# A change to a kernel

A Trainium2 kernel in raw Bass. Each change is traced through the code before it is run; then its result is given, and at the end why.

## The inputs

From the reference program:

~~~python
kernel_name = 'mk_recurrent_d1_jaxref_r2_9564ea'
_drawn_inputs = setup_inputs
def setup_inputs(seed: int=0):
    np.random.seed(seed)
    _w = jnp.asarray
    def _L0_attn_setup():
        import jax, jax.numpy as jnp
        import numpy as np
        D_MODEL = 1024
        N_HEADS = 16
        HEAD_DIM = D_MODEL // N_HEADS
        SCALE = HEAD_DIM ** (-0.5)
        key = jax.random.key(seed)
        ks = jax.random.split(key, 9)
        B, L, D = (4, 2048, D_MODEL)
        s = 1.0 / np.sqrt(D)
        inp = {'x': jax.random.normal(ks[0], (B, L, D), dtype=jnp.float32)}
        inp['Wq'] = jax.random.normal(ks[1], (D, D), dtype=jnp.float32) * s
        inp['bq'] = jnp.zeros((D,), dtype=jnp.float32)
        inp['Wk'] = jax.random.normal(ks[2], (D, D), dtype=jnp.float32) * s
        inp['bk'] = jnp.zeros((D,), dtype=jnp.float32)
        inp['Wv'] = jax.random.normal(ks[3], (D, D), dtype=jnp.float32) * s
        inp['bv'] = jnp.zeros((D,), dtype=jnp.float32)
        inp['Wo'] = jax.random.normal(ks[4], (D, D), dtype=jnp.float32) * s
        inp['bo'] = jnp.zeros((D,), dtype=jnp.float32)
        return inp
    _L0_attn_in = _L0_attn_setup()
    def _L0_ffn_setup():
        import jax, jax.numpy as jnp
        import numpy as np
        E = 8
        K = 2
        CAP = 256
        H = 1024
        F = 4096
        key = jax.random.key(seed)
        ks = jax.random.split(key, 6)
        inp = {'hidden_states': jax.random.normal(ks[0], (2, 512, H), jnp.float32), 'router_w': jax.random.normal(ks[1], (E, H), jnp.float32) * (0.01 / np.sqrt(H)), 'w1': jax.random.normal(ks[2], (F, H), jnp.float32) * (1.0 / np.sqrt(H)), 'b1': jax.random.normal(ks[3], (F,), jnp.float32) * 0.01, 'w2': jax.random.normal(ks[4], (H, F), jnp.float32) * (1.0 / np.sqrt(F)), 'b2': jax.random.normal(ks[5], (H,), jnp.float32) * 0.01}
        return inp
    _L0_ffn_in = _L0_ffn_setup()
    _d = {'L0_attn_x': _L0_attn_in['x'], 'L0_attn_Wq': _L0_attn_in['Wq'], 'L0_attn_bq': _L0_attn_in['bq'], 'L0_attn_Wk': _L0_attn_in['Wk'], 'L0_attn_bk': _L0_attn_in['bk'], 'L0_attn_Wv': _L0_attn_in['Wv'], 'L0_attn_bv': _L0_attn_in['bv'], 'L0_attn_Wo': _L0_attn_in['Wo'], 'L0_attn_bo': _L0_attn_in['bo'], 'L0_ffn_router_w': _L0_ffn_in['router_w'], 'L0_ffn_w1': _L0_ffn_in['w1'], 'L0_ffn_b1': _L0_ffn_in['b1'], 'L0_ffn_w2': _L0_ffn_in['w2'], 'L0_ffn_b2': _L0_ffn_in['b2']}
    _x0 = _d['L0_attn_x']
    _d['L0_attn_x'] = jax.random.normal(jax.random.fold_in(jax.random.key(seed), 1), (4, 1024, 1024), dtype=_x0.dtype)
    del _x0
    return _d
def setup_inputs(seed=0):
    import zlib
    import numpy as np
    out = dict(_drawn_inputs(seed))
    spreads = {'L0_attn_bq': (0.0, 0.432),
     'L0_attn_bk': (0.0, 0.333),
     'L0_attn_bv': (0.0, 0.1),
     'L0_attn_bo': (0.0, 2.0)}
    factors = {'L0_ffn_b1': 8.0, 'L0_ffn_b2': 8.0}
    for name, (base, spread) in spreads.items():
        noise = np.random.default_rng([zlib.crc32(name.encode()), seed]).standard_normal(out[name].shape)
        drawn = base * np.exp(spread * noise) if base else spread * noise
        out[name] = jnp.asarray(drawn.astype(out[name].dtype))
    for name, factor in factors.items():
        out[name] = (out[name] * factor).astype(out[name].dtype)
    return out
~~~

## The kernel

This version passes the check below. Parts that the changes do not touch are left out, as marked.

~~~python
from contextlib import ExitStack
import numpy as np
import concourse.bass as bass
from concourse import mybir
F32 = mybir.dt.float32
F16 = mybir.dt.float16
I32 = mybir.dt.int32
U32 = mybir.dt.uint32
ALU = mybir.AluOpType
ACT = mybir.ActivationFunctionType
AX = mybir.AxisListType
ds = bass.ds
P = 128
TOKENS, D, F = 4096, 1024, 4096
SEQ = 1024
EXPERTS, TOPK, CAPACITY = 8, 2, 256
# ... lines 17 to 19 left out
TILES = TOKENS // P
TOKEN_BLOCKS = TOKENS // 512
SEQ_TILES = SEQ // P
CH = D // P
SLOTS = EXPERTS * CAPACITY
SLOT_TILES = SLOTS // P
BLOCK = 512
BLOCKS = SLOTS // BLOCK
WIDE = SLOTS + P
GF = 256
FT = GF // P
# ... lines 31 to 38 left out
class Chain:
    def __init__(self, eng, sem, base=0):
        self.eng, self.sem, self.base, self.n = eng, sem, base, 0
    def step(self, ins):
        ins.then_inc(self.sem, 1)
        self.n += 1
    def wait(self):
        self.eng.wait_ge(self.sem, self.base + self.n)
    def link(self, ins):
        self.step(ins)
        self.wait()
def apart(eng):
    eng.nop(nofuse=True)
def build(nc, x, x_t, w_kv, router, w_groups, b_k, b_v, b_q, b_o, b_1, b_2, out):
    kvs_dram = nc.dram_tensor("kvs_dram", (CH, P, WIDE), F32, kind="Internal").ap()
    s_dram = nc.dram_tensor("s_dram", (SLOT_TILES, P, D), F32, kind="Internal").ap()
    meta_dram = nc.dram_tensor("meta_dram", (SLOTS, 2), I32, kind="Internal").ap()
    x_tiles = x.rearrange("(t p) d -> t p d", p=P)
    win_dram = kvs_dram.rearrange("c p s -> p c s")
    with ExitStack() as ctx:
        def sb(name, shape, dt):
            return ctx.enter_context(nc.sbuf_tensor(name, shape, dt))
        def sem(name):
            return ctx.enter_context(nc.semaphore(name))
# ... lines 63 to 68 left out
        def part(at, n):
            return arena_b[:, at * 1024:at * 1024 + n * 1024]
        x_in = [part(u, 1) for u in range(2)]
        x_hl = [part(2 + u, 1).bitcast(F16).rearrange("p (h d) -> p h d", h=2) for u in range(2)]
        xT = [part(4 + u, 1).bitcast(F16).rearrange("p (h c t) -> p h c t", h=2, c=CH) for u in range(2)]
        k_raw, k_exp, v_raw = part(6, 1), part(7, 1), part(8, 1)
        kv_hl = part(9, 1).bitcast(F16).rearrange("p (h e) -> p h e", h=2)
        window = [part(10 + u, 1).rearrange("p (c s) -> p c s", c=CH) for u in range(2)]
        bk_row, bv_row = part(12, 1), part(13, 1)
# ... lines 78 to 85 left out
        def table(at, name_dims, **dims):
            n = int(np.prod(list(dims.values())))
            at += 1024 * CH
            return xnT_f[:, at:at + n].rearrange(name_dims, **dims)
        N4 = TOPK * EXPERTS * TILES
        by_choice = dict(k=TOPK, e=EXPERTS, t=TILES)
# ... lines 92 to 94 left out
        run_mask = table(3 * N4, "p (a t) -> p a t", a=TOPK * EXPERTS, t=TILES)
        top_v = table(4 * N4, "p (t e) -> p t e", t=TILES, e=EXPERTS)
        top_i = table(4 * N4 + 256, "p (t e) -> p t e", t=TILES, e=EXPERTS).bitcast(U32)
        chosen = xnT_f[:, 1024 * CH + 4 * N4 + 512:1024 * CH + 4 * N4 + 768].bitcast(F16)\
            .rearrange("p (k e t) -> p k e t", **by_choice)
        sums_x = table(4 * N4 + 768, "p (t e) -> p t e", t=TILES, e=EXPERTS + 1)
        iota_i = xnT_f[:, 1024 * CH + 4 * N4 + 1100:1024 * CH + 4 * N4 + 1100 + P].bitcast(I32)
        ones_f = xnT_f[:, 1024 * CH + 4 * N4 + 1300:1024 * CH + 4 * N4 + 1300 + P]
        top_f = table(4 * N4 + 1500, "p (k t) -> p k t", k=TOPK, t=TILES)
# ... lines 104 to 115 stand in the diff
        before = sb("before", [P, P], F16)
        ones = sb("ones", [P, P], F16)
        iota = sb("iota", [P, P], F32)
        select = [sb(f"select{u}", [P, 2, P], F16) for u in range(2)]
        upto = [sb(f"upto{u}", [P, P], F16) for u in range(2)]
        rw_f = sb("rw_f", [P, CH, EXPERTS + 1], F32)
        rw_sum = sb("rw_sum", [P, EXPERTS], F32)
        logits = sb("logits", [P, TILES, EXPERTS], F32)
        bq_c = sb("bq_c", [P, CH], F32)
        b1_c = sb("b1_c", [P, F // P], F32)
# ... lines 126 to 133 left out
        keep = sb("keep", [P, TOPK, TILES], F32)
        prob = sb("prob", [P, TOPK, TILES], F32)
# ... lines 136 to 142 left out
        loops_f = sb("loops_f", [P, 2], F32)
        loops_i = sb("loops_i", [P, 2], I32)
        meta = sb("meta", [P, TILES, 2], I32)
        meta_s = sb("meta_s", [P, SLOT_TILES, 2], I32)
        go_on = sb("go_on", [P, TILES + 2], F32)
        carry = sb("carry", [P, CH], F32)
# ... lines 149 to 159 stand in the diff
        scaled, probs_ready = sem("scaled"), sem("probs_ready")
        chosen_ready, places_ready = sem("chosen_ready"), sem("places_ready")
        kept_ready, ranks_ready = sem("kept_ready"), sem("ranks_ready")
        tables_ready, meta_ready = sem("tables_ready"), sem("meta_ready")
        meta_filled, meta_stored, meta_loaded = sem("meta_filled"), sem("meta_stored"), sem("meta_loaded")
        rows_loaded = sem("rows_loaded")
        kx_loaded = [sem(f"kx_loaded{u}") for u in range(2)]
        stats_ready, var_ready, var_eps, rstd_ready = (sem(n) for n in ("stats_ready", "var_ready", "var_eps", "rstd_ready"))
        kx_ready, kxhi_ready, kxlo_ready = sem("kx_ready"), sem("kxhi_ready"), sem("kxlo_ready")
        stage_done, stage_dve, stage_act = sem("stage_done"), sem("stage_dve"), sem("stage_act")
        proj_done, proj_read = sem("proj_done"), sem("proj_read")
        kexp_ready, phik_ready = sem("kexp_ready"), sem("phik_ready")
        kv_ready, kvhi_ready, kvlo_ready = sem("kv_ready"), sem("kvhi_ready"), sem("kvlo_ready")
        win_ready, win_stored = sem("win_ready"), sem("win_stored")
        tail_stored = sem("tail_stored")
        sums_done, sums_stored = sem("sums_done"), sem("sums_stored")
        w_loaded = [sem(f"w_loaded{u}") for u in range(2)]
        whi_ready, wlo_ready = sem("whi_ready"), sem("wlo_ready")
        kvq_loaded = [sem(f"kvq_loaded{f}") for f in range(FT)]
        up_done, up_read = sem("up_done"), sem("up_read")
        hhi_ready, hlo_ready = sem("hhi_ready"), sem("hlo_ready")
        phi_ready, ctx_ready = sem("phi_ready"), sem("ctx_ready")
# ... lines 182 to 195 stand in the diff
            copy(xT[u][:, s // 2, c, :], both[:, :, 0, :])
# ... lines 197 to 214 stand in the diff
            def piece(g, q):
                sp.dma_start(stage[q % 2][:, :], w_groups[g, :, q, :]).then_inc(w_loaded[q % 2], 16)
            sp.wait_ge(wkv_ready, 2 * CH)
            for q in range(2):
                piece(0, q)
            sp.wait_ge(tables_ready, 1)
            pairs = sp.value_load(loops_i[0:1, 0:1], min_val=1, max_val=TILES // 2)
            with sp.Fori(0, pairs) as g:
                for u in range(2):
# ... lines 224 to 226 left out
                    sp.dma_start(x_in[u], x_tiles[(t + 2) % TILES]).then_inc(kx_loaded[u], 16)
                    at = sp.value_load(start_i[0:1, ds(t, 1)], min_val=0, max_val=SLOTS)
                    sp.wait_ge(win_ready, t + 2)
                    sp.wait_ge(win_stored, 16 * t + 32)
                    apart(sp)
                    sp.dma_start(win_dram[:, :, ds(at, P)], window[u]).then_inc(win_stored, 16)
            last = 2 * pairs
            at = sp.value_load(start_i[0:1, ds(last, 1)], min_val=0, max_val=SLOTS)
            sp.wait_ge(win_ready, last + 2)
            sp.wait_ge(win_stored, 16 * last + 32)
            apart(sp)
            sp.dma_start(win_dram[:, :, ds(at, P)], window[0]).then_inc(win_stored, 16)
            sp.wait_ge(win_stored, 16 * last + 48)
# ... lines 240 to 242 left out
            with sp.Fori(0, tails) as n:
                at = nc.s_assert_within(kept + n * P, 0, SLOTS)
                sp.wait_ge(tail_stored, 16 * n + 16)
                apart(sp)
                sp.dma_start(win_dram[:, :, ds(at, P)], window[0]).then_inc(tail_stored, 16)
            sp.wait_ge(tail_stored, 16 * tails + 16)
# ... lines 249 to 257 left out
            def group_steps(grp, attention):
                for j in range(BLOCKS):
                    if attention:
                        for f in range(FT):
                            sp.wait_ge(ctx_ready, FT * (BLOCKS * grp + j - 1) + f + 1 + FT)
                            sp.dma_start(kvq[f], kvs_dram[FT * grp + f, :, j * BLOCK:(j + 1) * BLOCK])\
# ... lines 264 to 270 left out
                for v in range(2):
                    copy_rows(2 * g + v)
                    group_steps(ATT_GROUPS + 2 * g + v, False)
            copy_rows(FFN_GROUPS - 2)
            copy_rows(FFN_GROUPS - 1)
# ... lines 276 to 287 stand in the diff
            nc.gpsimd.memset(ones[:, :], 1.0)
            nc.gpsimd.memset(ones_f, 1.0)
            nc.gpsimd.memset(rw_f[:, :, EXPERTS:EXPERTS + 1], 1.0)
            nc.gpsimd.memset(eps_c[:, :], EPS)
            nc.gpsimd.memset(power_c[:, :], -0.5)
# ... lines 293 to 298 left out
            nc.gpsimd.iota(iota_i, [[1, P]], base=0, channel_multiplier=0)
            nc.gpsimd.iota(meta[:, :, 0], [[P, TILES]], base=0, channel_multiplier=1)
            nc.gpsimd.memset(meta_s[:, :, 0], NO_ROW)
            nc.gpsimd.memset(meta_s[:, :, 1], 0)
            ch.link(nc.gpsimd.memset(ident[:, :], 0.0))
# ... lines 304 to 311 left out
            for u in range(2):
                last = nc.gpsimd.tensor_copy(select[u][:, 0, :], ident[:, :])
            last.then_inc(const_ready, 1)
            pool.dma_start(meta_dram.rearrange("(t p) c -> p t c", p=P), meta_s[:, :, :]).then_inc(meta_filled, 16)
            def reciprocal_deviation(u, n):
                pool.wait_ge(var_ready, n)
                nc.gpsimd.tensor_tensor(var[u][:, :], mv[u][:, 1:2], eps_c[:, :], ALU.add).then_inc(var_eps, 1)
# ... lines 319 to 328 left out
            pool.wait_ge(rows_loaded, 48)
            for b in range(SLOT_TILES):
                ins = nc.gpsimd.tensor_copy(acc[:, b, :], bias_row[:, :])
                if b % BLOCKS == BLOCKS - 1:
                    ins.then_inc(acc_ready, 1)
            pool.wait_ge(meta_ready, 1)
            pool.wait_ge(meta_filled, 16)
            for t in range(TILES):
                pool.indirect_dma_start(
                    meta_dram, bass.IndirectOffsetOnAxis(ap=slot_i[:, t:t + 1].bitcast(U32), axis=0), meta[:, t, :], None,
                    bounds_check=SLOTS - 1, oob_is_err=False).then_inc(meta_stored, 16)
            pool.wait_ge(meta_stored, 16 * TILES)
            pool.dma_start(meta_s[:, :, :], meta_dram.rearrange("(t p) c -> p t c", p=P)).then_inc(meta_loaded, 16)
            pool.wait_ge(acc_ready, BLOCKS)
            pool.dma_start(bias_row[:, :], b_2.to_broadcast((P, D))).then_inc(b2_loaded, 16)
            pool.wait_ge(b2_loaded, 16)
            ATT_STEPS = ATT_GROUPS * BLOCKS
            for b in range(BLOCKS):
                pool.wait_ge(down_added, 4 + 8 * (ATT_STEPS - BLOCKS + b + 1))
                rows = slice(b * (BLOCK // P), (b + 1) * (BLOCK // P))
                pool.dma_start(s_dram[rows].rearrange("t p e -> p t e"), acc[:, rows, :]).then_inc(s_stored, 16)
                pool.wait_ge(s_stored, 16 * (b + 1))
                for st in range(b * (BLOCK // P), (b + 1) * (BLOCK // P)):
# ... lines 352 to 377 stand in the diff
            for b in range(TOKEN_BLOCKS):
                act.wait_ge(scores_done, b + 1)
                if b >= 2:
                    act.wait_ge(logits_done, b - 1)
                nc.scalar.activation(by_expert[b % 2][0:EXPERTS + 1, :], scores(b % 2), ACT.Copy).then_inc(scores_read, 1)
                high_wkv(b)
            for u in range(2):
                act.wait_ge(kx_ready, u + 1)
                nc.scalar.activation(x_hl[u][:, HI, :], x_in[u], ACT.Copy, scale=XS).then_inc(kxhi_ready, 1)
            for q in range(CH, 2 * CH):
                high_wkv(q)
            def copy(dst, src):
                return nc.scalar.activation(dst, src, ACT.Copy)
            for s in (0, 2):
                act.wait_ge(stage_done, s + 1)
                read_selected(copy, 0, s, 2, slice(0, P), stage_act)
            act.wait_ge(tables_ready, 1)
            pairs = act.value_load(loops_i[0:1, 0:1], min_val=1, max_val=TILES // 2)
            with act.Fori(0, pairs) as g:
                for u in range(2):
                    t = 2 * g + u
                    def exp_k(half):
                        act.wait_ge(proj_read, 4 + 4 * t + half + 1)
                        act.wait_ge(kv_ready, 2 * t + half + 1)
# ... lines 402 to 405 left out
                    at = act.value_load(start_i[0:1, ds(t + 2, 1)], min_val=0, max_val=SLOTS)
                    for s in (0, 2):
                        act.wait_ge(stage_done, 5 * t + 4 + 1 + s + 1)
                        apart(act)
                        read_selected(copy, 1 - u, s, 2 + (u + 1 + s) % 2, ds(at, P), stage_act)
# ... lines 411 to 413 left out
                    nc.scalar.activation(x_hl[u][:, HI, :], x_in[u], ACT.Copy, scale=XS).then_inc(kxhi_ready, 1)
                    for half in range(2):
                        act.wait_ge(kv_ready, 2 + 2 * t + half + 1)
                        e = slice(half * BLOCK, (half + 1) * BLOCK)
                        nc.scalar.activation(kv_hl[:, HI, e], v_raw[:, e], ACT.Copy, scale=KVS).then_inc(kvhi_ready, 1)
            def piece_hi(grp, par, q):
# ... lines 420 to 425 stand in the diff
            nc.scalar.activation(logits[:, :, :], logits[:, :, :], ACT.Exp)
            nc.scalar.activation(prob[:, :, :], prob[:, :, :], ACT.Exp).then_inc(probs_ready, 1)
            act.wait_ge(sums_done, 1)
            act.wait_ge(sums_stored, 1)
            def group_steps(grp, par, attention, last=False):
                for j in range(BLOCKS):
                    s = BLOCKS * grp + j
                    for f in range(FT):
# ... lines 434 to 436 left out
                        src = out_bank(FT * (j % 2) + f)
                        if attention:
                            bias = bq_c[:, ds(FT * grp + f, 1)]
                            nc.scalar.activation(q_exp[f], src, ACT.Exp, bias=bias, scale=INV_XW)
                            nc.scalar.activation(h_f32[f], src, ACT.Relu, bias=bias, scale=INV_XW).then_inc(up_read, 1)
                        else:
                            bias = b1_c[:, ds(FT * (grp - ATT_GROUPS) + f, 1)]
                            nc.scalar.activation(h_f32[f], src, ACT.Gelu, bias=bias, scale=INV_XW).then_inc(up_read, 1)
                    for f in range(FT):
# ... lines 446 to 449 left out
                        act.wait_ge(down_done, 8 * s + 8)
# ... lines 451 to 456 left out
                    if j >= 2:
                        act.wait_ge(down_done, 8 * s)
# ... lines 459 to 462 left out
            def gates(b):
                for k in range(BLOCK // P):
                    st = b * (BLOCK // P) + k
                    act.wait_ge(down_added, 4 + 8 * (STEPS - BLOCKS + b) + 2 * (k + 1))
                    if st >= 2:
                        act.wait_ge(fin_ready, st - 1)
                    nc.scalar.activation(fg[st % 2], acc[:, st, :], ACT.Silu,
                                         scale=meta_s[:, st, 1:2].bitcast(F32)).then_inc(g_ready, 1)
            with act.Fori(0, FFN_GROUPS // 2 - 1) as g:
                for v in range(2):
# ... lines 473 to 491 stand in the diff
                    ins = nc.vector.bn_stats(bn[u][:, half, :], x_in[u][:, half * 512:(half + 1) * 512])
                ins.then_inc(stats_ready, 1)
                dve.wait_ge(stats_ready, n)
                apart(dve)
                nc.vector.bn_aggr(mv[u][:, :], bn[u][:, :, :].rearrange("p a b -> p (a b)")).then_inc(var_ready, 1)
            def norm_x(u, col, n):
                dve.wait_ge(rstd_ready, n)
                nc.vector.tensor_copy(rstd_t[:, ds(col, 1)], rstd[u][:, :])
                nc.vector.tensor_scalar(x_in[u], x_in[u], mv[u][:, 0:1], rstd[u][:, :],
                                        ALU.subtract, ALU.mult).then_inc(kx_ready, 1)
            def low_x(u, n):
# ... lines 503 to 545 stand in the diff
            own.link(nc.vector.tensor_copy(flat4(totals), out_bank(1)))
            own.link(nc.vector.tensor_tensor_scan(flat4(running), run_mask[:, :, :].rearrange("p a t -> p (a t)"),
                                                  flat4(totals), 0.0, ALU.mult, ALU.add))
            own.link(nc.vector.tensor_tensor(flat4(place), flat4(running), flat4(totals), ALU.subtract))
            own.link(nc.vector.tensor_tensor(flat4(place), flat4(place), out_bank(0), ALU.add))
            for e in range(EXPERTS):
                ins = nc.vector.tensor_scalar(place[:, 1, e, :], place[:, 1, e, :], running[:, 0, e, TILES - 1:TILES],
                                              None, ALU.add)
            own.link(ins)
            own.link(nc.vector.scalar_tensor_tensor(flat4(place), flat4(place), float(CAPACITY), flat4(chosen),
                                                    ALU.is_lt, ALU.mult))
            own.link(nc.vector.tensor_reduce(keep[:, :, :], place[:, :, :, :].rearrange("p k e t -> p k t e"),
                                             AX.X, ALU.add))
# ... lines 559 to 564 stand in the diff
            own.link(nc.vector.tensor_copy(tile_kept, bank[1][:, 0:TILES]))
            own.link(nc.vector.tensor_tensor_scan(run_kept, run_mask[:, 0, :], tile_kept, 0.0, ALU.mult, ALU.add))
            own.link(nc.vector.tensor_tensor(start, run_kept, tile_kept, ALU.subtract))
            nc.vector.memset(start_i[:, 0:1], 0)
            nc.vector.tensor_copy(start_i[:, 1:TILES + 1], start)
            nc.vector.tensor_copy(start_i[:, TILES + 1:TILES + 2], run_kept[:, TILES - 1:TILES])
            own.link(nc.vector.tensor_tensor(start, start, rank[:, 0:TILES], ALU.add))
            own.link(nc.vector.scalar_tensor_tensor(start, start, -float(NO_ROW), kept, ALU.add, ALU.mult))
            own.link(nc.vector.tensor_scalar(start, start, float(NO_ROW), None, ALU.add))
            nc.vector.tensor_copy(slot_i[:, :], start)
            own.link(nc.vector.scalar_tensor_tensor(rank_kept[:, 0:TILES], rank[:, 0:TILES], 1.0, kept,
                                                    ALU.add, ALU.mult))
            own.link(nc.vector.tensor_scalar(rank_kept[:, 0:TILES], rank_kept[:, 0:TILES], -1.0, None, ALU.add))
            last_tile, count = small[:, 5, :], small[:, 6, :]
            own.link(nc.vector.scalar_tensor_tensor(last_tile, tile_kept, 0.0, iota[:, 1:TILES + 1],
                                                    ALU.is_gt, ALU.mult))
# ... lines 581 to 599 left out
            dve.wait_ge(wkv_ready, CH + 1)
# ... lines 601 to 606 left out
            dve.wait_ge(wkv_ready, 2 * CH)
            dve.wait_ge(rows_loaded, 48)
            pairs = dve.value_load(loops_i[0:1, 0:1], min_val=1, max_val=TILES // 2)
            def sums(u, t, n):
                dve.wait_ge(stage_done, n + 1)
                dve.wait_ge(win_stored, 16 * t + 16)
                dve.wait_ge(win_ready, t + 1)
                w = window[u]
                for c in range(2):
                    ins = nc.vector.scalar_tensor_tensor(
# ... lines 617 to 623 left out
            with dve.Fori(0, pairs) as g:
                for u in range(2):
                    t = 2 * g + u
                    e = [slice(h * BLOCK, (h + 1) * BLOCK) for h in range(2)]
                    def read_k(half):
                        dve.wait_ge(proj_done, 4 * t + half + 1)
                        nc.vector.scalar_tensor_tensor(k_raw[:, e[half]], out_bank(half), INV_XW, bk_row[:, e[half]],
                                                       ALU.mult, ALU.add).then_inc(proj_read, 1)
                    read_k(0)
                    sums(u, t, 5 * t + 4)
                    at = dve.value_load(start_i[0:1, ds(t + 2, 1)], min_val=0, max_val=SLOTS)
                    def read_odd(s):
                        dve.wait_ge(stage_done, 5 * t + 4 + 1 + s + 1)
                        read_selected(nc.vector.tensor_copy, 1 - u, s, 2 + (u + 1 + s) % 2, ds(at, P), stage_dve)
                    stats_x(u, t + 3, 16 * g + 32)
                    read_k(1)
                    read_odd(1)
                    norm_x(u, t + 2, t + 3)
                    kept_columns(u, t + 2)
                    nc.vector.tensor_scalar(upto[u][:, :], iota[:, :], rank[:, ds(t, 1)], None, ALU.is_ge)
                    for half in range(2):
                        dve.wait_ge(kexp_ready, 2 * t + half + 1)
                        ins = nc.vector.scalar_tensor_tensor(k_exp[:, e[half]], k_exp[:, e[half]], 1.0,
                                                             k_raw[:, e[half]], ALU.min, ALU.add)
                        ins.then_inc(phik_ready, 1)
                    low_x(u, t + 3)
                    for half in range(2):
                        dve.wait_ge(proj_done, 4 * t + 2 + half + 1)
                        own_v = nc.vector.scalar_tensor_tensor(v_raw[:, e[half]], out_bank(2 + half), INV_XW,
                                                               bv_row[:, e[half]], ALU.mult, ALU.add)
                        own_v.then_inc(proj_read, 1)
                        dve.wait_ge(proj_read, 4 + 4 * t + 2 + half + 1)
                        dve.wait_ge(phik_ready, 2 * t + half + 1)
                        nc.vector.tensor_tensor(v_raw[:, e[half]], v_raw[:, e[half]], k_exp[:, e[half]], ALU.mult)\
                          .then_inc(kv_ready, 1)
                        if half == 0:
                            read_odd(3)
                    for half in range(2):
                        dve.wait_ge(kvhi_ready, 2 * t + half + 1)
                        ins = nc.vector.scalar_tensor_tensor(kv_hl[:, LO, e[half]], v_raw[:, e[half]], KVS,
                                                             kv_hl[:, HI, e[half]], ALU.mult, ALU.subtract)
                        ins.then_inc(kvlo_ready, 1)
            kept = dve.value_load(start_i[0:1, TILES + 1:TILES + 2], min_val=0, max_val=SLOTS)
            tails = dve.value_load(loops_i[0:1, 1:2], min_val=1, max_val=SLOT_TILES + 1)
            with dve.Fori(0, tails) as n:
                at = nc.s_assert_within(kept + n * P, 0, SLOTS)
                nc.vector.tensor_copy(xnT[:, :, :, :].rearrange("p h c s -> p (h c) s")[:, :, ds(at, P)],
                                      zero_c[:, :].unsqueeze(2).to_broadcast((P, 2 * CH, P)))
            def piece_lo(grp, par, q):
                dve.wait_ge(whi_ready, PIECES * grp + q + 1)
                nc.vector.scalar_tensor_tensor(ring[par][:, q, LO, :], stage[q % 2][:, :], WS, ring[par][:, q, HI, :],
                                               ALU.mult, ALU.subtract).then_inc(wlo_ready, 1)
            for q in range(2):
                piece_lo(0, 0, q)
            last = 2 * pairs
# ... lines 679 to 682 left out
            own = Chain(dve, dve_weights)
# ... lines 684 to 691 left out
            own.link(nc.vector.tensor_tensor(prob[:, :, :], prob[:, :, :], keep[:, :, :], ALU.mult))
            own.link(nc.vector.tensor_tensor(prob[:, 0, :], prob[:, 0, :], prob[:, 1, :], ALU.add))
            nc.vector.tensor_tensor(meta[:, :, 1].bitcast(F32), prob[:, 0, :], z[:, :], ALU.mult).then_inc(meta_ready, 1)
            def low_h(s, j, attention):
                for f in range(FT):
                    dve.wait_ge(hhi_ready, FT * s + f + 1)
                    nc.vector.scalar_tensor_tensor(h_hl[j % 2][:, f, LO, :], h_f32[f], 1.0 if attention else HS,
                                                   h_hl[j % 2][:, f, HI, :], ALU.mult, ALU.subtract).then_inc(hlo_ready, 1)
            def add_down(s, j, factor, start_count, then=None):
                dve.wait_ge(acc_ready, start_count)
                for m in range(8):
                    dve.wait_ge(down_done, 16 + 8 * s + m + 1)
                    row = acc[:, 4 * (j % BLOCKS) + m // 2, (m % 2) * BLOCK:(m % 2 + 1) * BLOCK]
                    nc.vector.scalar_tensor_tensor(row, out_bank(4 + m % 4), factor, row, ALU.mult, ALU.add)\
                      .then_inc(down_added, 1)
# ... lines 707 to 719 stand in the diff
                    nc.vector.scalar_tensor_tensor(h_f32[f], q_exp[f], 1.0, h_f32[f], ALU.min, ALU.add).then_inc(phi_ready, 1)
                for f in range(FT):
                    dve.wait_ge(phi_ready, FT * s + f + 1)
                    dve.wait_ge(kvq_loaded[f], 16 * s + 16)
                    nc.vector.scalar_tensor_tensor(h_f32[f], h_f32[f], SCALE * CS, kvq[f], ALU.mult, ALU.mult)\
                      .then_inc(ctx_ready, 1)
            def body(base_group, attention, factor, count_at, last=False):
                n = 2 * BLOCKS
                for j in range(n + 1):
                    if j < n:
                        s = BLOCKS * base_group + j
                        grp = base_group + j // BLOCKS
                        if attention:
                            contexts(s, grp, j)
                        low_h(s, j, attention)
                        if not (last and j >= BLOCKS):
                            piece_lo(grp + 1, 1 - j // BLOCKS, j % BLOCKS)
# ... lines 737 to 748 stand in the diff
                body(ATT_GROUPS + 2 * g, False, 1.0 / (HS * WS), lambda b: BLOCKS + b + 1)
            body(GROUPS - 2, False, 1.0 / (HS * WS), lambda b: BLOCKS + b + 1, last=True)
        @block.tensor
# ... lines 752 to 760 stand in the diff
                    b = 2 * g + u
                    pe.wait_ge(xt_loaded[u], 16 * g + 16)
                    for c in range(CH):
                        ins = mm(scores(u), rw_f[:, c, :], xt_in[u][:, c, :], start=(c == 0), stop=(c == CH - 1))
                    ins.then_inc(scores_done, 1)
# ... lines 766 to 777 stand in the diff
            pe.wait_ge(kept_ready, 1)
            mm(bank[0][:, 0:TILES], before[:, :], kept_h[:, :], start=True, stop=True)
            mm(bank[1][:, 0:TILES], ones[:, :], kept_h[:, :], start=True, stop=True).then_inc(ranks_ready, 1)
            def select_x(u, s, pair):
                for c in range(4):
                    cc = 4 * (s % 2) + c
                    ins = mm(bank[pair][:, c * 2 * P:(c + 1) * 2 * P], x_hl[u][:, s // 2, cc * P:(cc + 1) * P],
# ... lines 785 to 792 left out
            pe.wait_ge(wkv_ready, CH)
            pairs = pe.value_load(loops_i[0:1, 0:1], min_val=1, max_val=TILES // 2)
            def project(u, t, n):
                pe.wait_ge(proj_read, 4 * t + n + 1)
# ... lines 797 to 810 left out
            with pe.Fori(0, pairs) as g:
                for u in range(2):
# ... lines 813 to 819 left out
                    for s in range(4):
# ... lines 821 to 825 left out
                        if s == 3:
                            pe.wait_ge(wkv_ready, 2 * CH)
# ... lines 828 to 848 left out
            def down(s, j, grp, par):
                pe.wait_ge(wlo_ready, PIECES * grp + PIECES)
                pe.wait_ge(hlo_ready, FT * s + FT + FT)
                for m in range(8):
# ... lines 853 to 860 left out
                    ins.then_inc(down_done, 1)
# ... lines 862 to 901 left out
~~~

## The check

Each version is built for the chip and then run in the instruction-level simulator with its race detector on. The run must end, and the outputs must be finite and agree with the reference within bounds. A version can fail by a data race, a semaphore race, a deadlock, NaN or inf, wrong values, a read of memory that it has not written, or a refusal by the build. The simulator fills memory that was never written with NaN and refuses most reads of bytes that still belong to an earlier tile.

## Change 1, to the kernel above

~~~diff
--- before.py
+++ after.py
@@ -104,12 +104,11 @@
         by_expert = [xnT_f[:, 12288 + BLOCK * u:12288 + BLOCK * (u + 1)] for u in range(2)]
         ident_f = xnT_f[:, 13312:13312 + EXPERTS + 1]
         xt_in = [part(2 + 4 * u, 4).rearrange("p (c t) -> p c t", c=CH) for u in range(2)]
-        FX = 4
-        fx = [part(i, 1) for i in range(FX)]
-        fs = [part(11 + u, 1) for u in range(2)]
+        FS = 4
+        fs = [part(i, 1) for i in range(FS)]
+        fg = [part(11 + u, 1) for u in range(2)]
         stage = [sb(f"stage{u}", [P, 1024], F32) for u in range(2)]
         bias_row = sb("bias_row", [P, D], F32)
-        fg = [part(13, 1), bias_row[:, :]]
         v_stage = [part(9, 1), part(6, 1), part(7, 1), part(8, 1), part(10, 1), part(11, 1),
                    stage[0][:, :], stage[1][:, :]]
         ident = sb("ident", [P, P], F16)
@@ -149,11 +148,13 @@
         bank = [ctx.enter_context(nc.psum_tensor(f"pair{i}", [P, 2 * BLOCK], F32)) for i in range(4)]
         def out_bank(i):
             return bank[i // 2][:, (i % 2) * BLOCK:(i % 2 + 1) * BLOCK]
+        sums_w_done = sem("sums_w_done")
         const_ready, ident_ready = sem("const_ready"), sem("ident_ready")
-        params_loaded = sem("params_loaded")
+        router_loaded, biases_loaded = sem("router_loaded"), sem("biases_loaded")
         pool_chain = sem("pool_chain")
         xt_loaded = [sem(f"xt_loaded{u}") for u in range(2)]
         scores_done, scores_read, logits_done = sem("scores_done"), sem("scores_read"), sem("logits_done")
+        logits_read = sem("logits_read")
         wkv_loaded = [sem(f"wkv_loaded{q}") for q in range(2 * CH)]
         wkv_hi, wkv_ready = sem("wkv_hi"), sem("wkv_ready")
         dve_route, dve_weights = sem("dve_route"), sem("dve_weights")
@@ -182,14 +183,16 @@
         down_done, down_added = sem("down_done"), sem("down_added")
         acc_ready, s_stored, b2_loaded = sem("acc_ready"), sem("s_stored"), sem("b2_loaded")
         copied = sem("copied")
-        g_ready, fx_loaded, fs_loaded = sem("g_ready"), [sem(f"fx_loaded{i}") for i in range(FX)], [sem(f"fs_loaded{u}") for u in range(2)]
-        gated_ready, fin_ready, fin_stored = sem("gated_ready"), sem("fin_ready"), sem("fin_stored")
+        g_ready, fin_ready, fin_stored = sem("g_ready"), sem("fin_ready"), sem("fin_stored")
+        fs_loaded = [sem(f"fs_loaded{i}") for i in range(FS)]
         block = ctx.enter_context(nc.Block())
-        PARAM_LOADS = 3
         INV_XW = 1.0 / (XS * WS)
         STEPS = BLOCKS * GROUPS
         def scores(u):
             return bank[2][0:EXPERTS + 1, u * BLOCK:(u + 1) * BLOCK]
+        def by_token(u):
+            n = (BLOCK // P) * (EXPERTS + 1)
+            return bank[0][:, u * BLOCK:u * BLOCK + n].rearrange("p (t e) -> p t e", e=EXPERTS + 1)
         def read_selected(copy, u, s, pair, at, signal):
             c = slice(4 * (s % 2), 4 * (s % 2) + 4)
             both = bank[pair][:, :].rearrange("p (c w t) -> p c w t", c=4, w=2)
@@ -197,18 +200,19 @@
             copy(xnT[:, s // 2, c, at], both[:, :, 1, :]).then_inc(signal, 1)
         @block.sync
         def _(sp):
-            sp.dma_start(rw_f[:, :, 0:EXPERTS], router).then_inc(params_loaded, 16)
-            sp.dma_start(bq_c[:, :], b_q).then_inc(params_loaded, 16)
-            sp.dma_start(b1_c[:, :], b_1).then_inc(params_loaded, 16)
-            for row, src in ((bk_row, b_k), (bv_row, b_v), (bias_row[:, :], b_o)):
-                sp.dma_start(row, src.to_broadcast((P, D))).then_inc(rows_loaded, 16)
-            for u in range(2):
-                sp.dma_start(x_in[u], x_tiles[u]).then_inc(kx_loaded[u], 16)
+            sp.dma_start(rw_f[:, :, 0:EXPERTS], router).then_inc(router_loaded, 16)
             for b in range(TOKEN_BLOCKS):
                 if b >= 2:
                     sp.wait_ge(scores_done, b - 1)
                 sp.dma_start(xt_in[b % 2], x_t[b]).then_inc(xt_loaded[b % 2], 16)
                 sp.dma_start(k_stage[b], w_kv[b]).then_inc(wkv_loaded[b], 16)
+                if b == 1:
+                    for u in range(2):
+                        sp.dma_start(x_in[u], x_tiles[u]).then_inc(kx_loaded[u], 16)
+            sp.dma_start(bq_c[:, :], b_q).then_inc(biases_loaded, 16)
+            sp.dma_start(b1_c[:, :], b_1).then_inc(biases_loaded, 16)
+            for row, src in ((bk_row, b_k), (bv_row, b_v), (bias_row[:, :], b_o)):
+                sp.dma_start(row, src.to_broadcast((P, D))).then_inc(rows_loaded, 16)
             sp.wait_ge(scores_done, TOKEN_BLOCKS)
             for q in range(CH, 2 * CH):
                 sp.dma_start(v_stage[q - CH], w_kv[q]).then_inc(wkv_loaded[q], 16)
@@ -276,12 +280,11 @@
             group_steps(GROUPS - 2, False)
             sp.wait_ge(down_done, 16 + 8 * (STEPS - BLOCKS))
             for st in range(SLOT_TILES):
-                u = st % 2
-                if st >= 2:
-                    sp.wait_ge(fin_ready, st - 1)
-                sp.dma_start(fs[u], s_dram[st]).then_inc(fs_loaded[u], 16)
-            sp.wait_ge(fs_loaded[0], 16 * (SLOT_TILES // 2))
-            sp.wait_ge(fs_loaded[1], 16 * (SLOT_TILES // 2))
+                if st >= FS:
+                    sp.wait_ge(fin_stored, 16 * (st - FS + 1))
+                sp.dma_start(fs[st % FS], s_dram[st]).then_inc(fs_loaded[st % FS], 16)
+            for i in range(FS):
+                sp.wait_ge(fs_loaded[i], 16 * (SLOT_TILES // FS))
         @block.gpsimd
         def _(pool):
             ch = Chain(pool, pool_chain)
@@ -352,26 +355,15 @@
                     ins = nc.gpsimd.tensor_copy(acc[:, st, :], bias_row[:, :])
                 ins.then_inc(acc_ready, 1)
             pool.wait_ge(meta_loaded, 16)
-            pool.wait_ge(down_done, 16 + 8 * (STEPS - BLOCKS))
             pool.wait_ge(copied, 16 * FFN_GROUPS)
-            def row_of(st):
-                return bass.IndirectOffsetOnAxis(ap=meta_s[:, st, 0:1].bitcast(U32), axis=0)
-            for st in range(SLOT_TILES + FX - 1):
-                if st < SLOT_TILES:
-                    if st >= FX:
-                        pool.wait_ge(fin_stored, 16 * (st - FX + 1))
-                    pool.indirect_dma_start(fx[st % FX], None, x, row_of(st), bounds_check=TOKENS - 1,
-                                            oob_is_err=False).then_inc(fx_loaded[st % FX], 16)
-                done = st - (FX - 1)
-                if done >= 0:
-                    pool.wait_ge(fin_ready, done + 1)
-                    pool.indirect_dma_start(out, row_of(done), fx[done % FX], None,
-                                            bounds_check=TOKENS - 1, oob_is_err=False).then_inc(fin_stored, 16)
+            for st in range(SLOT_TILES):
+                pool.wait_ge(fin_ready, st + 1)
+                pool.indirect_dma_start(
+                    out, bass.IndirectOffsetOnAxis(ap=meta_s[:, st, 0:1].bitcast(U32), axis=0), fs[st % FS], None,
+                    bounds_check=TOKENS - 1, oob_is_err=False, compute_op=ALU.add).then_inc(fin_stored, 16)
             pool.wait_ge(fin_stored, 16 * SLOT_TILES)
         @block.scalar
         def _(act):
-            act.wait_ge(params_loaded, 16 * PARAM_LOADS)
-            act.wait_ge(const_ready, 1)
             def high_wkv(q):
                 act.wait_ge(wkv_loaded[q], 16)
                 nc.scalar.activation(wkv[:, q, HI, :], (k_stage + v_stage)[q], ACT.Copy, scale=WS).then_inc(wkv_hi, 1)
@@ -420,6 +412,7 @@
                 act.wait_ge(w_loaded[q % 2], 16 * (2 * grp + q // 2 + 1))
                 nc.scalar.activation(ring[par][:, q, HI, :], stage[q % 2][:, :], ACT.Copy, scale=WS)\
                   .then_inc(whi_ready, 1)
+            act.wait_ge(biases_loaded, 32)
             for q in range(PIECES):
                 piece_hi(0, 0, q)
             act.wait_ge(scaled, 1)
@@ -473,19 +466,21 @@
                     group_steps(ATT_GROUPS + 2 * g + v, v, False)
             group_steps(GROUPS - 2, 0, False)
             act.wait_ge(meta_loaded, 16)
-            act.wait_ge(acc_ready, 2 * BLOCKS)
             group_steps(GROUPS - 1, 1, False, last=True)
             gates(BLOCKS - 1)
         @block.vector
         def _(dve):
             scratch = [small[:, 0, n:n + 1] for n in range(TILES)]
-            for i, (s, n) in enumerate(((proj_read, 4), (win_stored, 32), (tail_stored, 16),
+            for i, (s, n) in enumerate(((logits_read, 2), (proj_read, 4), (win_stored, 32), (tail_stored, 16),
                          (kv_ready, 2), (up_read, 4), (down_done, 16), (down_added, 4), (hlo_ready, FT),
                          (ctx_ready, FT))):
                 nc.vector.memset(scratch[i], 0.0).then_inc(s, n)
             dve.wait_ge(const_ready, 1)
             nc.vector.tensor_copy(iota[:, :], iota_i)
             nc.vector.tensor_copy(ident_f, ident[:, 0:EXPERTS + 1]).then_inc(ident_ready, 1)
+            own = Chain(dve, dve_route)
+            dve.wait_ge(sums_w_done, 1)
+            own.link(nc.vector.tensor_scalar(rw_sum[:, :], bank[3][:, 0:EXPERTS], -1.0 / D, None, ALU.mult))
             def stats_x(u, n, loaded):
                 dve.wait_ge(kx_loaded[u], loaded)
                 for half in range(2):
@@ -503,43 +498,39 @@
                 dve.wait_ge(kxhi_ready, n)
                 nc.vector.scalar_tensor_tensor(x_hl[u][:, LO, :], x_in[u], XS, x_hl[u][:, HI, :],
                                                ALU.mult, ALU.subtract).then_inc(kxlo_ready, 1)
-            for u in range(2):
-                stats_x(u, u + 1, 16)
-            for u in range(2):
-                norm_x(u, u, u + 1)
             def low_wkv(q):
                 dve.wait_ge(wkv_hi, q + 1)
                 nc.vector.scalar_tensor_tensor(wkv[:, q, LO, :], (k_stage + v_stage)[q], WS, wkv[:, q, HI, :],
                                                ALU.mult, ALU.subtract).then_inc(wkv_ready, 1)
-            for q in range(CH):
-                low_wkv(q)
-            own = Chain(dve, dve_route)
-            dve.wait_ge(logits_done, TOKEN_BLOCKS)
-            nc.vector.tensor_copy(sums_x[:, :, :].rearrange("p t e -> p (t e)"), bank[0][:, 0:TILES * (EXPERTS + 1)])
-            own.link(nc.vector.tensor_scalar(rw_sum[:, :], bank[3][:, 0:EXPERTS], -1.0 / D, None, ALU.mult))
-            for e in range(EXPERTS):
-                ins = nc.vector.scalar_tensor_tensor(logits[:, :, e], sums_x[:, :, EXPERTS], rw_sum[:, e:e + 1],
-                                                     sums_x[:, :, e], ALU.mult, ALU.add)
-            own.link(ins)
+            for b in range(TOKEN_BLOCKS):
+                u, tb = b % 2, slice(b * (BLOCK // P), (b + 1) * (BLOCK // P))
+                whole = (P, BLOCK // P, EXPERTS)
+                dve.wait_ge(logits_done, b + 1)
+                own.link(nc.vector.tensor_copy(sums_x[:, tb, :], by_token(u)))
+                nc.vector.tensor_tensor(logits[:, tb, :], sums_x[:, tb, EXPERTS:EXPERTS + 1].to_broadcast(whole),
+                                        rw_sum[:, :].unsqueeze(1).to_broadcast(whole), ALU.mult).then_inc(logits_read, 1)
+                dve.wait_ge(logits_read, b + 3)
+                own.link(nc.vector.tensor_tensor(logits[:, tb, :], logits[:, tb, :], sums_x[:, tb, 0:EXPERTS], ALU.add))
+                for t in range(tb.start, tb.stop):
+                    ins = nc.vector.max(top_v[:, t, :], logits[:, t, :])
+                own.link(ins)
+                for t in range(tb.start, tb.stop):
+                    ins = nc.vector.max_index(top_i[:, t, :], top_v[:, t, :], logits[:, t, :])
+                own.link(ins)
+                own.link(nc.vector.tensor_copy(top_f[:, :, tb].rearrange("p k t -> p t k"), top_i[:, tb, 0:TOPK]))
+                for k in range(TOPK):
+                    ins = nc.vector.tensor_tensor(
+                        chosen[:, k, :, tb], top_f[:, k, tb].unsqueeze(1).to_broadcast((P, EXPERTS, BLOCK // P)),
+                        iota[:, 0:EXPERTS].unsqueeze(2).to_broadcast((P, EXPERTS, BLOCK // P)), ALU.is_equal)
+                ins.then_inc(chosen_ready, 1)
+                low_wkv(b)
+                if b == 1:
+                    for u in range(2):
+                        stats_x(u, u + 1, 16)
+                    for u in range(2):
+                        norm_x(u, u, u + 1)
             low_x(0, 1)
             low_x(1, 2)
-            for t in range(TILES):
-                ins = nc.vector.max(top_v[:, t, :], logits[:, t, :])
-            own.link(ins)
-            for t in range(TILES):
-                ins = nc.vector.max_index(top_i[:, t, :], top_v[:, t, :], logits[:, t, :])
-            own.link(ins)
-            for k in range(TOPK):
-                nc.vector.tensor_tensor(prob[:, k, :], top_v[:, :, k], top_v[:, :, 0], ALU.subtract)
-            nc.vector.tensor_tensor(logits[:, :, :], logits[:, :, :],
-                                    top_v[:, :, 0:1].to_broadcast((P, TILES, EXPERTS)), ALU.subtract)
-            for k in range(TOPK):
-                ins = nc.vector.tensor_copy(top_f[:, k, :], top_i[:, :, k])
-            own.link(ins)
-            for k in range(TOPK):
-                for e in range(EXPERTS):
-                    ins = nc.vector.tensor_scalar(chosen[:, k, e, :], top_f[:, k, :], float(e), None, ALU.is_equal)
-            ins.then_inc(chosen_ready, 1)
             def flat4(a):
                 return a[:, :, :, :].rearrange("p k e t -> p (k e t)")
             dve.wait_ge(places_ready, 1)
@@ -559,6 +550,10 @@
             kept = small[:, 1, :]
             own.link(nc.vector.tensor_tensor(kept, keep[:, 0, :], keep[:, 1, :], ALU.max))
             nc.vector.tensor_copy(kept_h[:, :], kept).then_inc(kept_ready, 1)
+            for k in range(TOPK):
+                nc.vector.tensor_tensor(prob[:, k, :], top_v[:, :, k], top_v[:, :, 0], ALU.subtract)
+            nc.vector.tensor_tensor(logits[:, :, :], logits[:, :, :],
+                                    top_v[:, :, 0:1].to_broadcast((P, TILES, EXPERTS)), ALU.subtract)
             dve.wait_ge(ranks_ready, 1)
             tile_kept, run_kept, start = small[:, 2, :], small[:, 3, :], small[:, 4, :]
             nc.vector.tensor_copy(rank[:, 0:TILES], bank[0][:, 0:TILES])
@@ -707,13 +702,9 @@
                     if then is not None and m % 2 and m >= 3:
                         then(m // 2 - 1)
             def result(st):
-                u = st % 2
                 dve.wait_ge(g_ready, st + 1)
-                dve.wait_ge(fs_loaded[u], 16 * (st // 2 + 1))
-                nc.vector.tensor_tensor(fs[u], fs[u], fg[u], ALU.mult).then_inc(gated_ready, 1)
-                dve.wait_ge(gated_ready, st + 1)
-                dve.wait_ge(fx_loaded[st % FX], 16 * (st // FX + 1))
-                nc.vector.tensor_tensor(fx[st % FX], fx[st % FX], fs[u], ALU.add).then_inc(fin_ready, 1)
+                dve.wait_ge(fs_loaded[st % FS], 16 * (st // FS + 1))
+                nc.vector.tensor_tensor(fs[st % FS], fs[st % FS], fg[st % 2], ALU.mult).then_inc(fin_ready, 1)
             def contexts(s, grp, j):
                 for f in range(FT):
                     dve.wait_ge(up_read, 4 + FT * s + f + 1)
@@ -737,12 +728,11 @@
                     if j >= 1:
                         b = (j - 1) % BLOCKS
                         tile = (BLOCK // P) * b
-                        now = last and j == n
+                        now = last and j > BLOCKS
                         add_down(BLOCKS * base_group + j - 1, j - 1, factor, count_at(b),
-                                 (lambda k: result(SLOT_TILES - BLOCK // P + k)) if now else None)
-                        if last and j > BLOCKS:
-                            for k in range(BLOCK // P - 1 if now else 0, BLOCK // P):
-                                result(tile + k)
+                                 (lambda k: result(tile + k)) if now else None)
+                        if now:
+                            result(tile + BLOCK // P - 1)
             with dve.Fori(0, ATT_GROUPS // 2) as g:
                 body(2 * g, True, 1.0 / (CS * WS), lambda b: b + 1)
             with dve.Fori(0, FFN_GROUPS // 2 - 1) as g:
@@ -752,9 +742,10 @@
         def _(pe):
             mm = nc.tensor.matmul
             pe.wait_ge(const_ready, 1)
-            pe.wait_ge(params_loaded, 16 * PARAM_LOADS)
+            pe.wait_ge(router_loaded, 16)
             for c in range(CH):
-                mm(bank[3][:, 0:EXPERTS], ones_f, rw_f[:, c, 0:EXPERTS], start=(c == 0), stop=(c == CH - 1))
+                ins = mm(bank[3][:, 0:EXPERTS], ones_f, rw_f[:, c, 0:EXPERTS], start=(c == 0), stop=(c == CH - 1))
+            ins.then_inc(sums_w_done, 1)
             pe.wait_ge(ident_ready, 1)
             with pe.Fori(0, TOKEN_BLOCKS // 2) as g:
                 for u in range(2):
@@ -766,12 +757,13 @@
                 for u in range(2):
                     b = 2 * g + u
                     pe.wait_ge(scores_read, b + 1)
+                    pe.wait_ge(logits_read, b + 1)
                     for i in range(BLOCK // P):
-                        ins = mm(bank[0][:, ds((BLOCK // P * b + i) * (EXPERTS + 1), EXPERTS + 1)],
+                        ins = mm(by_token(u)[:, i, :],
                                  by_expert[u][0:EXPERTS + 1, i * P:(i + 1) * P], ident_f[0:EXPERTS + 1, :],
                                  start=True, stop=True)
                     ins.then_inc(logits_done, 1)
-            pe.wait_ge(chosen_ready, 1)
+            pe.wait_ge(chosen_ready, TOKEN_BLOCKS)
             picks = chosen[:, :, :, :].rearrange("p k e t -> p (k e t)")
             mm(out_bank(0), before[:, :], picks, start=True, stop=True)
             mm(out_bank(1), ones[:, :], picks, start=True, stop=True).then_inc(places_ready, 1)
~~~

### Trace

1. Hunks in order.
 - `fx` goes, `fs` becomes four slots `part(0..3)`, and `fg` moves to `part(11)`, `part(12)`.
 - New semaphores `sums_w_done`, `router_loaded`, `biases_loaded` and `logits_read`. `fs_loaded` has four entries.
 - `by_token(u)` puts 36 columns in each half of `bank[0]`.
 - SP load order: router first, x tiles at b==1, biases and rows after the blocks.
 - SP tail: `fs` loads gated by `fin_stored`.
 - Pool tail: the x gather goes, and the scatter to `out` accumulates.
 - ACT: early waits removed, `biases_loaded` wait added, `acc_ready` wait removed.
 - DVE: routing done per token block, `prob` and logits subtraction moved later, `result` shortened and interleaved.
 - PE: `sums_w_done`, `logits_read`, `chosen_ready` at 8.

2. Arena slots. Do `part(0..3)` and `part(11,12)` still have users when they are written? SP writes `fs` after `sp.wait_ge(down_done, 16 + 8 * (STEPS - BLOCKS))`, the point at which the old code wrote both `fx` in parts 0..3 and `fs` in parts 11 and 12. ACT writes `fg` after `down_added` reaches 4+8*(STEPS-BLOCKS+b)+2, and each add follows its down. Closed. `fg` no longer sits in `bias_row`, so removing `act.wait_ge(acc_ready, 2 * BLOCKS)` exposes nothing.

3. Startup deadlock. DVE waits on `sums_w_done` after raising `ident_ready`. PE needs only `const_ready` and `router_loaded` for that sum, and waits on `ident_ready` afterwards. No cycle.

4. `logits_read` starts at 2 from the memset. PE at b=0 wants 1, b=1 wants 2, b=2 wants 3, and b=7 wants 8. DVE's multiply of block b raises it to b+3, after `own.link(nc.vector.tensor_copy(sums_x[:, tb, :], by_token(u)))` has completed. So PE rewrites half u only after its read. Halves are 512 fp32 apart, hence separate 2 KiB banks, so DVE and PE do not share a bank. The four transposing matmuls each start and stop on disjoint columns, so bit clearing harms no accumulation.

5. `rw_sum` is linked before use, and `dve.wait_ge(logits_read, b + 3)` orders the add behind the multiply. `max`, `max_index`, the `top_f` copy and the comparison are each linked. `iota` holds 0..127 along the free axis, so comparing with `iota[:, 0:EXPERTS]` gives the old `float(e)` test. PE waits for `chosen_ready` 8, the last block. Then `out_bank(0)` and `out_bank(1)` overwrite the `by_token` banks, whose reads were linked.

6. x tiles at b==1: DVE's `stats_x` and `norm_x` need Pool's reciprocal, which stands before Pool's `rows_loaded` wait in the printed order. `low_x` needs `kxhi_ready`, which ACT raises after its eight blocks. ACT needs only `scores_done`, `logits_done` and wkv loads, and DVE reaches `kx_ready` at b==1. No cycle. `x_hl` aliases `xt_in[0]`, but ACT has by then waited for `scores_done` 8.

7. Moved `prob` and logits subtraction read `top_v` after `kept_ready`. Could ACT's early `xnT` writes hit it? `top_v` covers float words 10240..10495. The s=2 copies at columns 0..127 land at words 8704, 9792, 10880 and 11968, 64 words each. None overlaps. Wider writes wait for `tables_ready`. `scaled` is raised in left-out lines.

8. ACT without `const_ready` and `params_loaded`: its block copies depend on PE, which waits for `const_ready`. `bq_c` and `b1_c` are used only after `act.wait_ge(biases_loaded, 32)`, the sum of both loads. Legal count.

9. Tail on DVE: `then(k)` fires at m=3, 5, 7. The gate of k=0 needs two adds of that block, already issued, so the interleave asks for less than it has. `gates(b)` for b<3 is called in left-out lines. The old code also finished those results before `low_h` of the next j, so ACT needed to supply them at that point too.

10. Tail values: `out` first receives x through `copied`, waited at 16*FFN_GROUPS, then gets the gated rows added. The Trainium skill allows accumulation only for GpSimd DMAs, which this is. Repeated rows in one DMA would lose addends, but each kept token has one slot, and empty slots hold `NO_ROW`, dropped by `bounds_check`. Different stores therefore touch different rows.

11. `fin_stored`. Which increments can satisfy SP's waits? SP at st=4 executes `sp.wait_ge(fin_stored, 16 * (st - FS + 1))`, value 16, then overwrites `fs[0]`. Pool issues store st after only `pool.wait_ge(fin_ready, st + 1)`. All four slots 0..3 are loaded without waiting, so `fin_ready` can reach 4 with no store finished. Stores 0, 1, 2 and 3 can be in flight at once, all incrementing `fin_stored`.

12. Did the old code have this overlap? At iteration st Pool had issued stores 0..st-FX, exactly st-FX+1 of them, and then waited for 16*(st-FX+1): everything issued. No partial wait existed. Now the value 16 may be made up of increments from store 0 and store 1 together. The Trainium skill's DMA page says that a DMA's sixteen increments come from engines that finish independently, and that two DMAs in flight on one semaphore let a wait pass before the earlier one has landed.

13. Does something else serialise the stores? Nothing between two Pool stores waits on `fin_stored`; only the final `16 * SLOT_TILES` does. The same queue is not an order of completion by the same page. DVE's `result(1)` needs `g_ready` 2 and `fs_loaded[1]` 16, neither tied to store 0. ACT's `act.wait_ge(fin_ready, st - 1)` ties to DVE, not to the store. At st=15 the wait is 192, with stores 12..14 possibly in flight likewise: st=12 waits for 144 while stores 9..11 may add to it.

14. Other multi-flight semaphores here, `meta_stored`, `copied`, `rows_loaded` and `biases_loaded`, are waited at their full total, and `fs_loaded` is per slot. `fin_stored` in SP is the one partial count. If passed early, `fs[0]` is overwritten while store 0 still reads it, a memory race following from the same fault.

15. Weighing: the routing rework closes at each step. The fault is SP's partial wait on `fin_stored`, which increments of different unordered scatters can meet. It rests on the program's order rather than on a particular schedule, although a checker that takes one queue's DMAs as completing in order would let it through. The forecast is a semaphore race, with a data race on `fs` as its companion.

Verdict before the run: it fails with a semaphore race (chance of passing: 30 in 100).

### Result

The version failed with a semaphore race.

~~~text
SemaphoreRace: SP (I-622) waits for semaphore $188 fin_stored >= 16, which can be met by Pool (I-875) (incremented it to 16) and also by Pool (I-879) (incremented it to 32): on hardware the wait may pass after either.
~~~

## Trying a fix

Steps 11 to 13 found this fault. I-622 is SP's `fin_stored` wait for 16 at st=4; I-875 and I-879 are Pool's scatters 0 and 1, both in flight on that count. The repair must order each scatter after the previous one's sixteen increments; a wait in Pool's loop supplies this without new semaphores.

~~~diff
--- before.py
+++ after.py
@@ -362,5 +362,5 @@
                     out, bass.IndirectOffsetOnAxis(ap=meta_s[:, st, 0:1].bitcast(U32), axis=0), fs[st % FS], None,
                     bounds_check=TOKENS - 1, oob_is_err=False, compute_op=ALU.add).then_inc(fin_stored, 16)
-            pool.wait_ge(fin_stored, 16 * SLOT_TILES)
+                pool.wait_ge(fin_stored, 16 * (st + 1))
         @block.scalar
         def _(act):
~~~

Scatter st+1 is issued only after 16 * (st + 1) increments, so SP's wait for 16 * (st - FS + 1) counts exactly the scatters through st - FS, and later increments follow the counted ones. The last iteration keeps the final wait. No cycle arises: a scatter waits for nothing from SP once issued. The accumulating writes to `out` also become ordered. The remaining risk is a hidden fault in the interleaved `result` calls or the reworked routing. Chance of passing: 80 in 100.

The patched version passed the check.

The run confirms the cause, and the forecast held: no second fault showed in the routing or the `result` calls. The patched version was not run on a chip. The patch cures the fault but adds more order than needed, so the try's sentence that the repair must order each scatter after the previous one's increments is too strong: it gives up the overlap of scatters from different slots, also for the last ones, whose slots are never reloaded. The code shows a narrower place, one store semaphore per slot, as `fs_loaded` has.

## Why change 1 failed

A partial count names a finished DMA only if later increments on that semaphore are ordered after the counted ones or after the wait. The race message applies this rule, and the Trainium skill's DMA page backs it: the sixteen engines finish independently.

Before the change Pool itself waited before each reuse, when its count covered all the stores issued so far.

A chip could be harmed: an early pass lets row tile 4 from `s_dram` overwrite `fs[0]` while store 0 still reads it. This was not run and depends on timing.

The trace in hindsight. The forecast was right, by the true cause. Steps 11 to 13 decided it, and step 12 correctly found that the old Pool loop had issued exactly st-FX+1 stores at its wait.

One clause of step 5 is false, without effect on the forecast: the comparison is not linked. It only raises `chosen_ready`, for which PE waits before it reads `chosen`.

Step 6 rests partly on left-out Pool lines for the calls of the reciprocal, step 7 on the unprinted line raising `scaled` and the unprinted shape of `xnT`, step 9 on left-out `gates` calls, and steps 10 and 14 on the left-out lines behind `copied`. The result settles step 15's doubt whether the checker takes one queue's DMAs as completing in order: it does not. The message does not report the companion race on `fs`; in the patched version Pool's wait after each scatter makes SP's count stand for finished stores, so each reload follows its store.

To carry over. At each wait for a partial count, for instance when a change moves a slot-reuse wait away from the engine that issues the stores, ask which increments the wait does not count. Each must be ordered after the wait or after the counted increments; if one is ordered after neither, the count does not say which store finished.
